# A change to a kernel

A Trainium2 kernel in raw Bass. Each change is traced through the code before it is run; then its result is given, and at the end why.

## The inputs

The reference program's inputs, by name, type and shape:

~~~text
L0_attn_x: float32 [2, 1024, 256]
L0_attn_weight_qkv: float32 [3072, 256]
L0_attn_weight_proj: float32 [256, 2048]
L0_ffn_SU_ug: float32 [256]
L0_ffn_SU_dp: float32 [1024]
L0_ffn_Wscale_ug: float32 [2048]
L0_ffn_Wscale_dp: float32 [256]
L0_ffn_W_up: float32 [1024, 256]
L0_ffn_W_gate: float32 [1024, 256]
L0_ffn_W_down: float32 [256, 1024]
L0_c: float32 [2, 256]
L0_wmod: float32 [256, 1536]
~~~

## The kernel

This version passes the check below. Parts that the changes do not touch are left out, as marked.

~~~python
import numpy as np
import concourse.bass as bass
from concourse import mybir
from contextlib import ExitStack
F32 = mybir.dt.float32
F32R = mybir.dt.float32r
ALU = mybir.AluOpType
ACT = mybir.ActivationFunctionType
AX = mybir.AxisListType
P = 128
B, SEQ, HID = 2, 1024, 256
NKV, QPG, D = 4, 4, 128
INTER = 1024
KH = HID // P
NT = SEQ // P
NM = INTER // P
CH = 512
CT = CH // P
NC_B = SEQ // CH
LP = 2
QB = 32
NQ = P // QB
WIDE = SEQ + P
WHOLE = 2
NP = NT // LP
GW = (QPG + 1) * D
GV = 2 * D
NV = NT // 2
SCALE = float(D) ** -0.5
EPS = 1e-5
MASKED = -1e30
TURNS = B * NKV
NW = NT // 2
WINDOWS = [(NT - 1 - p, p) for p in range(NW)]
HEAD = 3
UNITS = []
for big, small in WINDOWS:
    UNITS += [(big, j) for j in range(HEAD)] + [(small, j) for j in range(small + 1)] + [(big, j) for j in range(HEAD, big + 1)]
NU = len(UNITS)
LAST = {i: max(n for n, u in enumerate(UNITS) if u[0] == i) for i in range(NT)}
SCORED = [i for pair in WINDOWS for i in pair]
FINISHED = [i for big, small in WINDOWS for i in (small, big)]
SA, CA, GA, SB, CB, GB = range(6)
QS = [[("q", h, half) for h in range(QPG)] for half in range(2)]
VS = [("v", 0, n) for n in range(NV)]
CHUNKS_FIRST = [("k", 0, 0)] + QS[0] + [("k", 0, 1)] + QS[1] + VS
CHUNKS_EVEN = [("k", 0, 0), ("k", 0, 1)] + QS[1] + VS + QS[0]
CHUNKS_ODD = [("k", 0, 0), ("k", 0, 1)] + QS[1] + QS[0]
LAG = 2
def chunks(t):
    if t % 2:
        return CHUNKS_ODD
    return CHUNKS_EVEN if t else CHUNKS_FIRST
def window(i):
    return min(i, NT - 1 - i)
CHUNKS_AT = [(4, 4, 3, 3), (3, 3, 2, 2)]
def walk():
    def scores(t, i):
        return [(t, "S", i, h) for h in range(QPG)]
    s7 = scores(0, NT - 1)
    out = [(0, "C", 0, 0), (0, "C", 1, 0), (0, "L0", 0, 0), (0, "C", 2, 0), (0, "LH0", 0, 0), (0, "C", 3, 0), (0, "M", 0, 0)]
    out += [(0, "C", c, 0) for c in (4, 5, 6)] + [(0, "G", 0, 0), (0, "C", 7, 0), (0, "WM", 0, 0), (0, "WP", 0, 0)]
    out += [(0, "C", c, 0) for c in (8, 9, 10, 11)] + [s7[0], (0, "C", 12, 0), s7[1], (0, "C", 13, 0)] + s7[2:]
    for t in range(TURNS):
        s0, s6 = scores(t, 0), scores(t, NT - 2)
        rest = [(t - 1, "Y", i, 0) for i in WINDOWS[-1][::-1]] if t else []
        out += rest[:1] + [(t, "VS", 0, 0)] + s0[3 if t else 0:] + ([s6[0]] if t else []) + rest[1:]
        out += [(t, "WP", 0, 0)] if t else []
        behind, due = [], []
        def value():
            n = behind.pop(0)
            out.append((t, "V", n, 0))
            if due and due[0][0] == 1:
                out.append((t, "Y", due.pop(0)[1], 0))
            for row in due:
                row[0] -= 1
            if n == LAST[UNITS[n][0]]:
                due.append([3 if n >= NU - 3 else 2, UNITS[n][0]])
        for p, pair in enumerate(WINDOWS):
            units = [n for n, u in enumerate(UNITS) if u[0] in pair]
            fill = [[] for _ in units]
            if p + 1 < NW:
                for k, item in enumerate([item for i in WINDOWS[p + 1] for item in scores(t, i)][p == 0 and t > 0:]):
                    fill[k + (p == 0) * (1 if not t else (k > 1) + (k > 2))].append(item)
            elif t + 1 < TURNS:
                left = [(t + 1, "C", c, 0) for c in range(len(chunks(t + 1)))]
                for k, many in enumerate(CHUNKS_AT[(t + 1) % 2]):
                    fill[k] += left[:many]
                    del left[:many]
                for h, item in enumerate(scores(t + 1, NT - 1) + scores(t + 1, 0)[:1]):
                    fill[len(CHUNKS_AT[0]) + h].append(item)
                fill[1].append((t + 1, "WM", 0, 0))
            if p == 1:
                for k, what in ((0, "LF"), (3, "LN"), (5, "L"), (6, "LH"), (7, "LL")):
                    fill[k].append((t, what, 0, 0))
            if p == 2 and t + 1 < TURNS:
                fill[3].append((t, "W", 0, 0))
            if p == 3 and t == 1:
                for k in range(5):
                    fill[k + 3].append((t, "GB", k, 0))
            if t + 1 == TURNS and p > 1:
                fill[2].append((t, "B", p - 2, 0))
            if t + 1 == TURNS and p == 3:
                fill[5].append((t, "H", 0, 0))
            for n, extra in zip(units, fill):
                out += extra[:1] + [(t, "T", n, 0)] + extra[1:]
                behind.append(n)
                if len(behind) > LAG:
                    value()
        while behind:
            if len(behind) == LAG and t + 1 < TURNS:
                value()
                out += scores(t + 1, 0)[1:3]
            value()
        assert [i for _, i in due] == list(WINDOWS[-1][::-1])
    return out + [(TURNS - 1, "Y", i, 0) for i in WINDOWS[-1][::-1]]
WALK = walk()
TURNED = [(t, what, k) for t, what, n, _ in WALK for k in {"T": (n,), "L": (0,)}.get(what, ())]
PIECES = [0, 1, 4, 5, 2, 3]
FIRST = [("P", 0), ("P", 1), ("G", 0), ("P", 2), ("G", 1), ("D", 0), ("P", 3), ("G", 2), ("D", 1), ("P", 4), ("G", 3),
         ("D", 2), ("P", 5), ("G", 4), ("D", 3), ("L", 0), ("G", 5), ("D", 4), ("L", 1), ("G", 6), ("D", 5), ("L", 2),
         ("G", 7), ("L", 3), ("D", 6)]
def halves(i, h):
    n = i * P + (h + 1) * QB if i >= WHOLE else (i + 1) * P
    return (2, n // 2) if n > CH else (1, n)
def build(nc, x_in, wqkv, wv, wproj, wmod, c_cols, wug, wdn, su_ug, su_dp, ws_ug, ws_dp, ident_in, mask_in, had_in, out):
    ctx = ExitStack()
    with ctx:
        def sb(name, shape, dt=F32):
            return ctx.enter_context(nc.sbuf_tensor(name, shape, dt))
        def sem(name):
            return ctx.enter_context(nc.semaphore(name))
# ... lines 133 to 137 left out
        k_hi = sb("k_hi", [P, SEQ], F32R)
        k_lo = sb("k_lo", [P, SEQ], F32R)
        v_hi = sb("v_hi", [P, NT, D], F32R)
        v_lo = sb("v_lo", [P, NT, D], F32R)
        prob = sb("prob", [P, 2, QPG, SEQ + P])
        pt_hi = sb("pt_hi", [P, 3, CH], F32R)
        pt_lo = sb("pt_lo", [P, 3, CH], F32R)
        o_hi = sb("o_hi", [P, 2, CH], F32R)
        o_lo = sb("o_lo", [P, 2, CH], F32R)
        wv_raw = sb("wv_raw", [P, KH, GV])
        w_raw = sb("w_raw", [P, KH, GW])
        w_hi = sb("w_hi", [P, KH, GW], F32R)
        w_lo = sb("w_lo", [P, KH, GW], F32R)
        wp_raw = sb("wp_raw", [P, QPG, HID])
        wp_hi = sb("wp_hi", [P, QPG, HID], F32R)
        wp_lo = sb("wp_lo", [P, QPG, HID], F32R)
        raw_down = sb("raw_down", [P, NM * HID])
        sum_dn, dif_dn = (sb(name, [P, 2, KH, HID])[:, :, :, :] for name in ("sum_down", "dif_down"))
        had_r = [sb(f"had_r{n}", [P, 2 * P], F32R)[:, :] for n in range(2)]
        ga_row = sb("ga_row", [P, B, HID])
        gb_row = sb("gb_row", [P, B, HID])
        ws_row = sb("ws_row", [P, HID])
        cols = sb("cols", [P, 6, KH, B])
        ident = sb("ident", [P, P])
        mask_f = sb("mask_f", [P, SEQ + P - QB])
# ... lines 163 to 179 left out
        def part(start, *shape):
            size = int(np.prod(shape))
            names = "abcd"[:len(shape)]
            return flat[:, start:start + size].rearrange(
                f"p ({' '.join(names)}) -> p {' '.join(names)}", **dict(zip(names, shape)))
        wv_split = sb("wv_split", [P, 2, KH, GV], F32R)
        wv_hi, wv_lo = wv_split[:, 0, :, :], wv_split[:, 1, :, :]
        v_raw = raw_down[:, :].rearrange("p (g j d) -> p g j d", g=2, j=NT)
        xhat = [xhat0, part(0, LP, HID)]
        h32 = [h320, part(512, KH, LP * P)]
        wmod_sb = part(1024, KH, 6 * HID)
        guard_a, guard_b = sum_dn[:, 0, :, :], sum_dn[:, 1, :, :]
        had_f = prob[:, 0, 0, 0:CH].rearrange("p (a n) -> p a n", a=2)
        raw = [prob[:, n // 2, n % 2 * 2:n % 2 * 2 + 2, CH:2 * CH] for n in range(4)]
        raw += [raw_down[:, n * KH * CH:(n + 1) * KH * CH].rearrange("p (k n) -> p k n", k=KH) for n in range(2)]
        raw_dn = raw_down[:, :].rearrange("p (a k o n) -> p a k o n", a=2, k=KH, o=2)
        g32, silu = (prob[:, 0, n * 2:n * 2 + 2, 0:CH] for n in range(2))
        scaled = prob[:, 1, 0, 0:SEQ].rearrange("p (t n) -> p t n", t=CT)
        o_out = prob[:, 1, 2, 0:SEQ].rearrange("p (t n) -> p t n", t=CT)
        raw_hi = [w_hi[:, :, 0:CH], o_hi[:, :, :]]
        raw_lo = [w_lo[:, :, 0:CH], o_lo[:, :, :]]
        wu_hi = q_hi[:, :, :].rearrange("p (k b) n -> p k (b n)", k=KH)
        wu_lo = q_lo[:, :, :].rearrange("p (k b) n -> p k (b n)", k=KH)
        wd_hi = [a[:, :].rearrange("p (m n) -> p m n", m=4) for a in (k_hi, k_lo)]
        wd_lo = [a[:, :, :].rearrange("p m d -> p (m d)").rearrange("p (m n) -> p m n", m=4) for a in (v_hi, v_lo)]
        g_hi, g_lo = pt_hi, pt_lo
        psum = [ctx.enter_context(nc.psum_tensor(f"ps{n}", [P, 2 * CH], F32)) for n in range(4)]
        S = [psum[0], psum[1]]
        T = [psum[2][:, 0:CH], psum[2][:, CH:2 * CH]]
        X = [psum[3][:, 0:CH], psum[3][:, CH:2 * CH]]
        O = [X[(window(i) + (i < CT)) % 2] for i in range(NT)]
# ... lines 211 to 228 left out
        LN_SLOTS = [2, 1, 1]
# ... lines 230 to 232 left out
        s_done, max_done, exp_done = sem("scores_done"), sem("max_done"), sem("exp_done")
# ... lines 234 to 236 left out
        y_done, add_done = sem("y_done"), sem("x_added")
        w_ready, wp_ready = sem("w_ready"), sem("wp_ready")
        raw_s = [sem(f"raw_loaded{n}") for n in range(5)]
        had_s, fly_s = sem("had_loaded"), sem("butterflies")
        rhi_s, rlo_s, fmm_s, fhi_s, wf_ok = (sem("raw_hi_done"), sem("raw_lo_done"), sem("hadamard_done"),
                                             sem("wf_hi"), sem("wf_ready"))
        rlo0_s, rhi1_s = sem("raw_lo_first_done"), sem("raw_hi_second_done")
        gu_s, silu_s, g32_s, ghi_s, g_ok = sem("gate_up_done"), sem("silu_done"), sem("g32_done"), sem("g_hi_done"), sem("g_ready")
        dn_s, scaled_s, fin_s, out_s = sem("down_done"), sem("down_scaled"), sem("out_ready"), [sem(f"out_stored{a}") for a in range(KH)]
        PER_PE = {qkv_done: 12, s_done: 32, t_done: NU, pv_done: NU, y_done: NT}
        PER_ACT = {qkv_hi: 10, v_raw_s: 2, v_hi_s: 2, exp_done: 32, pth_done: NU, oh_done: NT}
        PER_DVE = {qkv_lo: 10, v_lo_s: 2, max_done: 32, ptl_done: NU, ol_done: NT, add_done: NT}
        PER_POOL = {prob_done: 32, rinv_done: 32}
        per = {s.name: n for d in (PER_PE, PER_ACT, PER_DVE, PER_POOL) for s, n in d.items()}
        def this(s, t, k):
            return (t + 1) * per[s.name] + k
        def multiplied(t, c):
            return this(qkv_done, t, c) + t % 2 * 2
        def bank_number(t, c):
            return (c if t == 0 else c - len(chunks(t))) % 4
        def bank(t, c):
            if t == 0 and c >= 8:
                return X[c % 2]
            n = bank_number(t, c)
            return S[n // 2][:, n % 2 * CH:(n % 2 + 1) * CH]
        def nth(t, c):
            return len([x for x in chunks(t)[:c] if (x[0] == "v") == (chunks(t)[c][0] == "v")]) + 1
        def ring(t, what, n=0):
            return T[TURNED.index((t, what, n)) % 2]
        def ring_free(t, what, n=0):
            m = TURNED.index((t, what, n)) - 2
            if m < 0:
                return ln[0]["lo"], NP + LN_SLOTS[0]
            t, what, n = TURNED[m]
            if what == "T":
                return ptl_done, this(ptl_done, t, n + 1)
            return ln[1]["h32"], t + 2
        def evicted(t, c):
            s = v_raw_s if chunks(t)[c][0] == "v" else qkv_lo
            return s, this(s, t, nth(t, c))
        def scored(i, h):
            return SCORED.index(i) * QPG + h + 1
        def place(i):
            return window(i) % 2 * 2 + (i < CT)
        def row(i, h, start=0, stop=None):
            at = WIDE - (i + 1) * P if i >= CT else 0
            return prob[:, window(i) % 2, h, at + start:at + (halves(i, h)[0] * halves(i, h)[1] if stop is None else stop)]
        def query_rows(q):
            return q[:, :, :].rearrange("p h n -> p (h n)")
        def queries(q, i, h):
            return query_rows(q)[:, i * CH + h * P:i * CH + (h + 1) * P]
        def query_chunk(q, h, half):
            part = query_rows(q)[:, half * QPG * CH:(half + 1) * QPG * CH]
            return part.rearrange("p (b h q) -> p b h q", h=QPG, q=QB)[:, :, h, :]
        def by_squares(columns):
            return columns.rearrange("p (b q) -> p b q", q=QB)
        def head_order(columns):
            return columns.rearrange("p (a h q) -> p h a q", a=NQ, h=QPG)
        def by_head(columns):
            return columns.rearrange("p (h a q) -> p h a q", a=NQ, h=QPG)
        def out_slot(i):
            return FINISHED.index(i) % 2
        def score_banks(i, h):
            at = 0 if halves(i, h)[0] == 2 else h // 2 * CH
            return S[h % 2][:, at:at + halves(i, h)[0] * CH]
        def ln_step(r, b, g, slot):
            if r == 1:
                return b * NKV + g, b * -NT + g * LP + NT, b * -1 + 1, b
            n = g * LN_SLOTS[r] + slot
            return n, r // 2 * NT + n * LP, r // 2, r // 2
        W = [X if n == 1 else T for n in range(len(PIECES))]
        def g_slot(m):
            return 2 if m == NM - 1 else m % 2
        def ln_bank(r, b, g, slot):
            if r == 1:
                return ring(b * NKV + g, "L")
            return T[g % 2] if r == 2 else T[slot]
# ... lines 314 to 318 left out
            def load_x(c):
                sp.dma_start(x[:, c * CT:(c + 1) * CT, :],
                             x_in[c * CT:(c + 1) * CT, :, :].rearrange("t p n -> p t n")).then_inc(x_in_s[min(c, NC_B)], 16)
            def load_wmod(n):
                part_n = slice((0, 2, 6)[n] * HID, (0, 2, 6)[n + 1] * HID)
                sp.dma_start(wmod_sb[:, :, part_n], wmod[:, part_n].rearrange("(k p) n -> p k n", p=P)).then_inc(wmod_s[n], 16)
# ... lines 325 to 365 left out
        def _(pool):
# ... lines 367 to 372 left out
            def ln_rstd(r, b, g, slot):
                n = ln_step(r, b, g, slot)[0]
                pool.wait_ge(ln[r]["vare"], n + 1)
                g_.tensor_tensor(rstd[:, slot, :], vare[:, slot, :], mhalf[:, :], ALU.pow).then_inc(ln[r]["rstd"], 1)
            def ln_low(r, b, g, slot):
                n, block, _, _ = ln_step(r, b, g, slot)
                pool.wait_ge(ln[r]["hi"], n + LN_SLOTS[r] + 1)
                at = bass.ds(block * P, LP * P)
                g_.tensor_tensor(h_lo[:, :, at], h32[slot][:, :, :], h_hi[:, :, at].bitcast(F32), ALU.subtract).then_inc(ln[r]["lo"], 1)
            def split_w():
                g_.tensor_scalar(w_hi[:, :, :], w_raw[:, :, :], 1.0, 1.0, ALU.mult, ALU.mult).then_inc(w_hi_s, 1)
            def split_wv(t):
                pool.wait_ge(wvraw_s, (t // 2 + 1) * 16)
                if t:
                    pool.wait_ge(qkv_done, multiplied(t - 1, len(chunks(t - 1))))
                g_.tensor_scalar(wv_hi, wv_raw[:, :, :], 1.0, 1.0, ALU.mult, ALU.mult).then_inc(wv_hi_s, 1)
                pool.wait_ge(wv_hi_s, t // 2 + 1)
                g_.tensor_tensor(wv_lo, wv_raw[:, :, :], wv_hi.bitcast(F32), ALU.subtract).then_inc(wv_ready, 1)
            for r, slots in enumerate(LN_SLOTS):
                if r:
                    pool.sem_inc(ln[r]["lo"], slots)
            pool.wait_ge(pool_self, 1)
            for slot in range(2):
                ln_rstd(0, 0, 0, slot)
            for slot in range(2):
                ln_rstd(0, 0, 1, slot)
            def butterfly(stage):
                w = raw_dn
                if stage == 0:
                    pool.wait_ge(raw_s[4], 16)
                    g_.tensor_tensor(sum_dn, w[:, :, :, 0, :], w[:, :, :, 1, :], ALU.add)
                    g_.tensor_tensor(dif_dn, w[:, :, :, 0, :], w[:, :, :, 1, :], ALU.subtract).then_inc(fly_s, 1)
                else:
                    pool.wait_ge(fly_s, 1)
                    for one, z in enumerate((sum_dn, dif_dn)):
                        g_.tensor_tensor(w[:, 0, :, one, :], z[:, 0, :, :], z[:, 1, :, :], ALU.add)
                        last = g_.tensor_tensor(w[:, 1, :, one, :], z[:, 0, :, :], z[:, 1, :, :], ALU.subtract)
                    last.then_inc(fly_s, 1)
            def scale_wp(t):
                pool.wait_ge(gate_ok, 1)
                pool.wait_ge(wpraw_s, (t + 1) * 16)
                g_.tensor_tensor(wp_raw[:, :, :], wp_raw[:, :, :],
                                 ga_row[:, t // NKV:t // NKV + 1, :].to_broadcast([P, QPG, HID]), ALU.mult).then_inc(wp_scaled, 1)
            def split_wp(t):
                pool.wait_ge(y_done, this(y_done, t, 0))
                pool.wait_ge(wp_scaled, t + 1)
                pool.sem_inc(pool_gate, 1)
                g_.tensor_scalar(wp_hi[:, :, :], wp_raw[:, :, :], 1.0, 1.0, ALU.mult, ALU.mult).then_inc(wp_hi_s, 1)
                pool.wait_ge(wp_hi_s, t + 1)
                g_.tensor_tensor(wp_lo[:, :, :], wp_raw[:, :, :], wp_hi[:, :, :].bitcast(F32), ALU.subtract).then_inc(wp_ready, 1)
            def normalise(t, i, h):
                e = scored(i, h)
                at = place(i)
                pool.wait_ge(exp_done, this(exp_done, t, e))
                g_.tensor_tensor(rinv[:, at, h:h + 1], rsum[:, at, h:h + 1], mone[:, :], ALU.pow).then_inc(rinv_done, 1)
                pool.wait_ge(rinv_done, this(rinv_done, t, e))
                pool.sem_inc(pool_gate, 1)
                if WHOLE <= i < CT and h < NQ - 1:
                    g_.memset(prob[:, window(i) % 2, h, i * P + (h + 1) * QB:(i + 1) * P], 0.0)
                g_.tensor_scalar(row(i, h), row(i, h), rinv[:, at, h:h + 1], 1.0, ALU.mult, ALU.mult).then_inc(prob_done, 1)
            for t, what, n, h in WALK:
                if what == "G":
                    pool.wait_ge(mods_read, 1)
                    for h in range(NQ - 1):
                        last = g_.memset(prob[:, :, h, WIDE - P + (h + 1) * QB:WIDE], 0.0)
# ... lines 438 to 444 left out
                if what == "W":
                    pool.wait_ge(wraw_s, (t + 2) * 16)
                    pool.wait_ge(qkv_done, multiplied(t, len(chunks(t))))
                    split_w()
                    pool.wait_ge(w_hi_s, t + 1)
                    g_.tensor_tensor(w_lo[:, :, :], w_raw[:, :, :], w_hi[:, :, :].bitcast(F32),
                                     ALU.subtract).then_inc(w_ready, 1)
                    if t % 2:
                        split_wv(t + 1)
                if what == "M":
                    split_wv(0)
                if what == "B":
                    butterfly(n)
                if what == "WM":
                    scale_wp(t)
                if what == "WP":
                    split_wp(t)
            def raw_high(n):
                if n >= 2:
                    pool.wait_ge(fmm_s, (n - 1) * KH)
                g_.tensor_scalar(raw_hi[n % 2], raw[PIECES[n]], 1.0, 1.0, ALU.mult, ALU.mult).then_inc(rhi_s, 1)
            pool.wait_ge(raw_s[0], 16)
            raw_high(0)
            pool.wait_ge(rhi_s, 1)
            g_.tensor_tensor(raw_lo[0], raw[0], raw_hi[0].bitcast(F32), ALU.subtract).then_inc(rlo0_s, 1)
            pool.wait_ge(fly_s, 2)
            for n in range(2, len(PIECES)):
                if PIECES[n] < 4:
                    pool.wait_ge(raw_s[PIECES[n]], 16)
                raw_high(n)
            ln_rstd(2, 0, 0, 0)
            for n in range(NP):
                if n + 1 < NP:
                    ln_rstd(2, 0, n + 1, 0)
                ln_low(2, 0, n, 0)
        @block.scalar
        def _(act):
# ... lines 482 to 484 left out
            for r, slots in enumerate(LN_SLOTS):
                act.sem_inc(ln[r]["h32"], slots)
                act.sem_inc(ln[r]["hi"], slots)
            act.dma_start(ident[:, :], ident_in).then_inc(ident_s, 16)
            act.wait_ge(c_s, 16)
            a_.activation(sc[:, 1, :, :], sc[:, 0, :, :], ACT.Exp, scale=-1.0).then_inc(silu_e, 1)
            act.dma_start(su_u[:, :], su_ug).then_inc(small_s, 16)
            act.dma_start(su_d[:, :], su_dp).then_inc(small_s, 16)
            act.dma_start(ws_u[:, :], ws_ug).then_inc(small_s, 16)
            act.dma_start(ws_row[:, :], ws_dp).then_inc(small_s, 16)
            def ln_modulate(r, b, g, slot):
                n, block, batch, which = ln_step(r, b, g, slot)
                shift, gain = SA + 3 * which, CA + 3 * which
                act.wait_ge(ln[r]["lo"], n + 1)
                act.wait_ge(ln[r]["tr"], n + LN_SLOTS[r] + 1)
                for k in range(KH):
                    last = a_.activation(h32[slot][:, k, :], ln_bank(r, b, g, slot)[:, k * LP * P:(k + 1) * LP * P], ACT.Identity,
                                         scale=cols[:, bass.ds(gain, 1), k, bass.ds(batch, 1)].rearrange("p a b -> p (a b)"),
                                         bias=cols[:, bass.ds(shift, 1), k, bass.ds(batch, 1)].rearrange("p a b -> p (a b)"))
                last.then_inc(ln[r]["h32"], 1)
            act.wait_ge(wraw_s, 16)
            a_.activation(w_hi[:, :, :], w_raw[:, :, :], ACT.Copy).then_inc(w_first_s, 1)
            act.wait_ge(mod_ok, 1)
            for slot in range(2):
                ln_modulate(0, 0, 0, slot)
            def v_high(t):
                act.wait_ge(v_raw_s, this(v_raw_s, t // 2 * 2, NV))
                act.wait_ge(pv_done, this(pv_done, t, 0))
                for n in range(2):
                    a_.activation(v_hi[:, 4 * n:4 * n + 4, :], v_raw[:, t % 2, 4 * n:4 * n + 4, :], ACT.Copy).then_inc(v_hi_s, 1)
# ... lines 515 to 528 left out
            def exps():
                while waiting:
                    t, i, h = waiting.pop(0)
                    nb, w = halves(i, h)
                    act.wait_ge(max_done, this(max_done, t, scored(i, h)))
                    a_.activation(row(i, h).rearrange("p (a n) -> p a n", a=nb),
                                  score_banks(i, h).rearrange("p (a n) -> p a n", a=nb)[:, :, 0:w],
                                  ACT.Exp, bias=nmax[:, place(i), h:h + 1], scale=-1.0,
                                  accum_out=rsum[:, place(i), h:h + 1]).then_inc(exp_done, 1)
            for t, what, n, h in WALK:
# ... lines 539 to 552 left out
                if what == "S":
                    exps()
                    waiting.append((t, n, h))
                if what == "T":
                    act.wait_ge(t_done, this(t_done, t, n + 1))
                    a_.activation(pt_hi[:, n % 3, :], ring(t, "T", n), ACT.Copy).then_inc(pth_done, 1)
                    exps()
                if what == "V" and n == LAST[UNITS[n][0]]:
                    i = UNITS[n][0]
                    act.wait_ge(pv_done, this(pv_done, t, n + 1))
                    a_.activation(by_head(o_hi[:, out_slot(i), :]), head_order(O[i]), ACT.Copy).then_inc(oh_done, 1)
            act.wait_ge(small_s, 5 * 16)
            a_.activation(sc[:, 1, :, :], sc[:, 0, :, :], ACT.Silu)
            act.wait_ge(raw_s[1], 16)
            act.wait_ge(y_done, (TURNS + 1) * NT)
            a_.activation(raw_hi[1], raw[1], ACT.Copy).then_inc(rhi1_s, 1)
            def weights_high(n):
                piece = PIECES[n]
                for k in range(KH):
                    act.wait_ge(fmm_s, n * KH + k + 1)
                    if piece < 4:
                        a_.activation(wu_hi[:, k, piece * CH:(piece + 1) * CH], W[n][k], ACT.Identity,
                                      scale=su_u[:, k:k + 1]).then_inc(fhi_s, 1)
                    else:
                        for one in range(2):
                            m = 2 * (piece - 4) + one
                            last = a_.activation(wd_hi[k][:, m, :], W[n][k][:, one * HID:(one + 1) * HID],
                                                 ACT.Identity, scale=su_d[:, 4 * k + m:4 * k + m + 1])
                        last.then_inc(fhi_s, 1)
            def gate(c, m):
                act.wait_ge(g32_s, c * NM + m + 1)
                act.wait_ge(gu_s, c * NM + m + 1)
                a_.activation(silu[:, m % 2, :], S[m % 2][:, 0:CH], ACT.Silu,
                              scale=ws_u[:, NM + m:NM + m + 1]).then_inc(silu_s, 1)
# ... lines 587 to 597 left out
        def _(dve):
# ... lines 599 to 605 left out
            def link(ins):
                count[0] += 1
                ins.then_inc(dve_self, 1)
                dve.wait_ge(dve_self, count[0])
# ... lines 610 to 614 left out
            def guard(dst, tmp1, tmp2):
                link(v_.scalar_tensor_tensor(tmp1, dst, -1.0, dst, ALU.mult, ALU.max))
                link(v_.tensor_scalar(tmp1, tmp1, 0.25, None, ALU.max))
                link(v_.tensor_scalar(tmp2, dst, 0.0, 2.0, ALU.is_ge, ALU.mult))
                return v_.scalar_tensor_tensor(dst, tmp2, -1.0, tmp1, ALU.add, ALU.mult)
# ... lines 620 to 632 left out
            def ln_normalise(r, b, g, slot):
                s = ln[r]
                n, block, _, _ = ln_step(r, b, g, slot)
                dve.wait_ge(s["tr"], n + 1)
                dve.wait_ge(s["rstd"], n + 1)
                for j in range(LP):
                    last = v_.tensor_scalar(xhat[slot][:, j, :], x[:, bass.ds(block + j, 1), :].rearrange("p a n -> p (a n)"),
                                            mv[:, slot, j, 0:1], rstd[:, slot, j:j + 1], ALU.subtract, ALU.mult)
                last.then_inc(s["xhat"], 1)
            def ln_high(r, b, g, slot):
                n, block, _, _ = ln_step(r, b, g, slot)
                dve.wait_ge(ln[r]["h32"], n + LN_SLOTS[r] + 1)
                v_.tensor_copy(h_hi[:, :, block * P:(block + LP) * P], h32[slot][:, :, :]).then_inc(ln[r]["hi"], 1)
            def ln_low(r, b, g, slot):
                n, block, _, _ = ln_step(r, b, g, slot)
                dve.wait_ge(ln[r]["hi"], n + LN_SLOTS[r] + 1)
                at = slice(block * P, (block + LP) * P)
                v_.tensor_tensor(h_lo[:, :, at], h32[slot][:, :, :], h_hi[:, :, at].bitcast(F32), ALU.subtract).then_inc(ln[r]["lo"], 1)
# ... lines 651 to 672 left out
            def modulations():
                dve.wait_ge(mod_mm, 2)
                v_.tensor_copy(ga_row[:, :, :], X[0].rearrange("p (b n) -> p b n", b=B))
                v_.tensor_copy(gb_row[:, :, :], X[1].rearrange("p (b n) -> p b n", b=B))
                v_.tensor_copy(cols[:, SB:CB + 1, :, :],
                               T[1][:, SB * KH * B:(CB + 1) * KH * B].rearrange("p (v k b) -> p v k b", v=2, k=KH)).then_inc(mods_read, 1)
            def gates():
                dve.wait_ge(mods_read, 1)
                dve.wait_ge(small_s, 5 * 16)
                v_.tensor_scalar(cols[:, CB, :, :], cols[:, CB, :, :], 1.0, None, ALU.add).then_inc(mod_ok, 1)
                guard(ga_row[:, :, :], guard_a, guard_b).then_inc(gate_ok, 1)
            def gate_down(k):
                if k == 0:
                    link(v_.scalar_tensor_tensor(guard_a, gb_row[:, :, :], -1.0, gb_row[:, :, :], ALU.mult, ALU.max))
                if k == 1:
                    link(v_.tensor_scalar(guard_a, guard_a, 0.25, None, ALU.max))
                if k == 2:
                    link(v_.tensor_scalar(guard_b, gb_row[:, :, :], 0.0, 2.0, ALU.is_ge, ALU.mult))
                if k == 3:
                    link(v_.scalar_tensor_tensor(gb_row[:, :, :], guard_b, -1.0, guard_a, ALU.add, ALU.mult))
                if k == 4:
                    link(v_.tensor_tensor(gb_row[:, :, :], gb_row[:, :, :], ws_row[:, :].unsqueeze(1).to_broadcast([P, B, HID]),
                                          ALU.mult))
            def chunk(t, c):
                what, h, half = chunks(t)[c]
                span = slice(half * CH, (half + 1) * CH)
                dve.wait_ge(qkv_hi, this(qkv_hi, t, nth(t, c)))
                if what == "k":
                    v_.tensor_tensor(k_lo[:, span], bank(t, c), k_hi[:, span].bitcast(F32), ALU.subtract).then_inc(qkv_lo, 1)
                else:
                    v_.scalar_tensor_tensor(query_chunk(q_lo, h, half), by_squares(bank(t, c)), SCALE,
                                            query_chunk(q_hi, h, half).bitcast(F32), ALU.mult, ALU.subtract).then_inc(qkv_lo, 1)
            def v_low(t):
                for n in range(2):
                    dve.wait_ge(v_hi_s, this(v_hi_s, t, n + 1))
                    v_.tensor_tensor(v_lo[:, 4 * n:4 * n + 4, :], v_raw[:, t % 2, 4 * n:4 * n + 4, :],
                                     v_hi[:, 4 * n:4 * n + 4, :].bitcast(F32), ALU.subtract).then_inc(v_lo_s, 1)
            for t, what, n, h in WALK:
# ... lines 711 to 729 left out
                if what == "LF":
                    dve.wait_ge(x_in_s[2], (B - 1) * NC_B * 16)
                    dve.wait_ge(add_done, this(add_done, t, 0))
                    ln_front(1, t // NKV, t % NKV, 0)
                if what == "LN":
# ... lines 735 to 737 left out
                if what == "S":
                    nb, w = halves(n, h)
                    dve.wait_ge(s_done, this(s_done, t, scored(n, h)))
                    scores = score_banks(n, h).rearrange("p (a n) -> p a n", a=nb)[:, :, 0:w]
                    stop = SEQ if n >= WHOLE else SEQ + P - (h + 1) * QB
# ... lines 743 to 745 left out
                if what == "T":
                    dve.wait_ge(pth_done, this(pth_done, t, n + 1))
                    v_.tensor_tensor(pt_lo[:, n % 3, :], ring(t, "T", n), pt_hi[:, n % 3, :].bitcast(F32),
                                     ALU.subtract).then_inc(ptl_done, 1)
                if what == "V" and n == LAST[UNITS[n][0]]:
                    i = UNITS[n][0]
                    dve.wait_ge(oh_done, this(oh_done, t, FINISHED.index(i) + 1))
                    v_.tensor_tensor(by_head(o_lo[:, out_slot(i), :]), head_order(O[i]), by_head(o_hi[:, out_slot(i), :].bitcast(F32)),
                                     ALU.subtract).then_inc(ol_done, 1)
                if what == "Y":
                    dve.wait_ge(y_done, this(y_done, t, FINISHED.index(n) + 1))
                    tile = x[:, t // NKV * NT + n, :]
                    v_.tensor_tensor(tile, O[n][:, 0:HID], tile, ALU.add).then_inc(add_done, 1)
            def raw_low(n):
                if n == 1:
                    dve.wait_ge(rhi1_s, 1)
                else:
                    dve.wait_ge(rhi_s, n)
                v_.tensor_tensor(raw_lo[n % 2], raw[PIECES[n]], raw_hi[n % 2].bitcast(F32), ALU.subtract).then_inc(rlo_s, 1)
            def weights_low(n):
                piece = PIECES[n]
                for k in range(KH):
                    dve.wait_ge(fhi_s, n * KH + k + 1)
                    if piece < 4:
                        at = slice(piece * CH, (piece + 1) * CH)
                        v_.scalar_tensor_tensor(wu_lo[:, k, at], W[n][k], su_u[:, k:k + 1], wu_hi[:, k, at].bitcast(F32),
                                                ALU.mult, ALU.subtract).then_inc(wf_ok, 1)
                    else:
                        for one in range(2):
                            m = 2 * (piece - 4) + one
                            last = v_.scalar_tensor_tensor(wd_lo[k][:, m, :], W[n][k][:, one * HID:(one + 1) * HID],
                                                           su_d[:, 4 * k + m:4 * k + m + 1], wd_hi[k][:, m, :].bitcast(F32),
                                                           ALU.mult, ALU.subtract)
                        last.then_inc(wf_ok, 1)
            raw_low(1)
            def gated(c, m):
                dve.wait_ge(silu_s, c * NM + m + 1)
                v_.scalar_tensor_tensor(g32[:, m % 2, :], S[m % 2][:, CH:2 * CH], ws_u[:, m:m + 1], silu[:, m % 2, :],
                                        ALU.mult, ALU.mult).then_inc(g32_s, 1)
                dve.wait_ge(g32_s, c * NM + m + 3)
                v_.tensor_copy(g_hi[:, g_slot(m), :], g32[:, m % 2, :]).then_inc(ghi_s, 1)
                dve.wait_ge(ghi_s, c * NM + m + 1)
                v_.tensor_tensor(g_lo[:, g_slot(m), :], g32[:, m % 2, :], g_hi[:, g_slot(m), :].bitcast(F32),
                                 ALU.subtract).then_inc(g_ok, 1)
            def scale_out(c):
                for a in range(KH):
                    dve.wait_ge(dn_s, c * KH + a + 1)
                    v_.tensor_tensor(scaled[:, 2 * a:2 * a + 2, :], X[a].rearrange("p (j n) -> p j n", j=2),
                                     gb_row[:, bass.ds(c // NC_B, 1), :].to_broadcast([P, 2, HID]), ALU.mult).then_inc(scaled_s, 1)
            def finish(c):
                for a in range(KH):
                    dve.wait_ge(scaled_s, (c + 1) * KH + a + 1)
                    dve.wait_ge(out_s[a], (c + 1) * 16)
                    v_.tensor_tensor(o_out[:, 2 * a:2 * a + 2, :], scaled[:, 2 * a:2 * a + 2, :],
                                     x[:, bass.ds(c * CT + 2 * a, 2), :], ALU.add).then_inc(fin_s, 1)
            for what, n in FIRST:
                if what == "P":
# ... lines 803 to 827 left out
        def _(pe):
# ... lines 829 to 831 left out
            def three(dst, w_h, w_l, r_h, r_l, start, stop):
                mm(dst, w_h, r_h, start=start, stop=False)
                mm(dst, w_h, r_l, start=False, stop=False)
                return mm(dst, w_l, r_h, start=False, stop=stop)
            for r, slots in enumerate(LN_SLOTS):
                pe.sem_inc(ln[r]["tr"], slots)
            def modulation(dst, v):
                for k in range(KH):
                    for a in range(KH):
                        last = mm(dst[:, k * B:(k + 1) * B], wmod_sb[:, a, v * HID + k * P:v * HID + (k + 1) * P],
                                  sc[:, 1, a, :], start=a == 0, stop=a == KH - 1)
                return last
            def ln_transpose(r, b, g, slot):
                n = ln_step(r, b, g, slot)[0]
                if r == 0:
                    pe.wait_ge(ln[r]["h32"], n + 1)
                elif r == 2 and n > 0:
                    pe.wait_ge(ln[r]["h32"], n)
                pe.wait_ge(ln[r]["xhat"], n + 1)
                for k in range(KH):
                    for j in range(LP):
                        last = tr(ln_bank(r, b, g, slot)[:, (k * LP + j) * P:(k * LP + j + 1) * P],
                                  xhat[slot][:, j, k * P:(k + 1) * P], ident[:, :])
                last.then_inc(ln[r]["tr"], 1)
# ... lines 856 to 863 left out
            def modulations():
                pe.wait_ge(wmod_s[1], 16)
                pe.wait_ge(ln[0]["h32"], LN_SLOTS[0] + NP)
                for v in (SB, CB):
                    modulation(T[1][:, v * KH * B:(v + 1) * KH * B], v)
                for v, dst in ((GA, X[0]), (GB, X[1])):
                    for b in range(B):
                        for a in range(KH):
                            last = mm(dst[:, b * HID:(b + 1) * HID], scb[:, a, b, :], wmod_sb[:, a, v * HID:(v + 1) * HID],
                                      start=a == 0, stop=a == KH - 1)
                last.then_inc(mod_mm, 1)
# ... lines 875 to 906 left out
            for t, what, n, h in WALK:
# ... lines 908 to 950 left out
                if what == "V":
# ... lines 952 to 955 left out
                    elif j == 0 and i >= CT:
                        pe.wait_ge(add_done, this(add_done, t, 2 * p - 1))
                    elif j == 0:
                        pe.wait_ge(add_done, this(add_done, t, 2 * p))
                    if n == 0:
                        pe.wait_ge(v_lo_s, this(v_lo_s, t, 1))
# ... lines 962 to 966 left out
                if what == "Y":
# ... lines 968 to 971 left out
                    for q in range(QPG):
                        at = slice(q * P, (q + 1) * P)
                        last = three(O[n][:, 0:HID], o_hi[:, out_slot(n), at], o_lo[:, out_slot(n), at],
                                     wp_hi[:, q, :], wp_lo[:, q, :], q == 0, q == QPG - 1)
                    last.then_inc(y_done, 1)
            def weights(n):
                if n == 0:
                    pe.wait_ge(ptl_done, (TURNS + 1) * NU)
                    pe.wait_ge(consts, 1)
                    pe.wait_ge(rlo0_s, 1)
                else:
                    if n > 1:
                        pe.wait_ge(wf_ok, KH * n)
                    pe.wait_ge(rlo_s, n)
                mats = had_r[PIECES[n] // 4]
                plus, minus = mats[:, 0:P], mats[:, P:2 * P]
                for k in range(KH):
                    for src in (0, 1):
                        mat = minus if k and src else plus
                        mm(W[n][k], mat, raw_hi[n % 2][:, src, :], start=not src, stop=False)
                        last = mm(W[n][k], mat, raw_lo[n % 2][:, src, :], start=False, stop=bool(src))
                    last.then_inc(fmm_s, 1)
            def gate_up(c, m):
                pe.wait_ge(g32_s, c * NM + m + 1)
                at = m // 2 * CH + m % 2 * P
                for a in (0, 1):
                    for k in range(KH):
                        col = at + (0 if a else 2 * P)
                        last = three(S[m % 2][:, a * CH:(a + 1) * CH], wu_hi[:, k, col:col + P], wu_lo[:, k, col:col + P],
                                     h_hi[:, k, bass.ds(c * CH, CH)], h_lo[:, k, bass.ds(c * CH, CH)],
                                     k == 0, k == KH - 1)
                last.then_inc(gu_s, 1)
            def down(c, m):
                if m == 0:
                    pe.wait_ge(scaled_s, (c + 1) * KH)
                pe.wait_ge(g_ok, c * NM + m + 1)
                for tile in range(CT):
                    at = slice(tile * P, (tile + 1) * P)
                    last = three(X[tile // 2][:, tile % 2 * HID:(tile % 2 + 1) * HID],
                                 g_hi[:, g_slot(m), at], g_lo[:, g_slot(m), at],
                                 wd_hi[m // 4][:, m % 4, :], wd_lo[m // 4][:, m % 4, :], m == 0 and tile % 2 == 0, m == NM - 1 and tile % 2 == 1)
                    if m == NM - 1 and tile % 2:
                        last.then_inc(dn_s, 1)
            for what, n in FIRST:
                if what == "P":
                    weights(n)
                if what == "G":
                    if n == 0:
                        pe.wait_ge(ln[1]["lo"], TURNS + LN_SLOTS[1])
                    if n % 2 == 0:
                        pe.wait_ge(wf_ok, KH * (PIECES.index(n // 2) + 1))
                    gate_up(0, n)
                if what == "D":
# ... lines 1025 to 1027 left out
                if what == "L":
                    if n == 0:
                        pe.wait_ge(wf_ok, KH * len(PIECES))
                    ln_transpose(2, 0, n, 0)
            with pe.Fori(1, B * NC_B) as c:
# ... lines 1033 to 1042 left out
def kernel(**inputs):
    import concourse.bacc as bacc
    from concourse.bass_utils import run_bass_kernel_spmd
    def get(name):
        return np.asarray(inputs[name])
# ... lines 1048 to 1054 left out
    wdn = get("L0_ffn_W_down").reshape(HID, 2, 2, 2, P)
    wdn = wdn.transpose(4, 2, 1, 3, 0).reshape(P, NM * HID)
    n = np.arange(P)
    had = np.array([[1.0]])
    while len(had) < P:
        had = np.block([[had, had], [had, -had]])
    had = np.concatenate([s * had / n ** 0.5 for n in (HID, INTER) for s in (1, -1)], axis=1).astype(np.float32)
    arrays = {
        "x": x, "wqkv": w, "wv": wv, "wproj": wp, "wmod": get("L0_wmod"),
        "c": get("L0_c").reshape(B, KH, P).transpose(2, 1, 0), "wug": wug, "wdn": wdn,
        "su_ug": get("L0_ffn_SU_ug").reshape(KH, P).T, "su_dp": get("L0_ffn_SU_dp").reshape(NM, P).T,
        "ws_ug": get("L0_ffn_Wscale_ug").reshape(2 * NM, P).T, "ws_dp": np.broadcast_to(get("L0_ffn_Wscale_dp"), (P, HID)),
        "ident": np.eye(P, dtype=np.float32),
# ... lines 1068 to 1073 left out
    for name, a in arrays.items():
        a = np.ascontiguousarray(a)
        feed[f"in_{name}"] = a
        args.append(nc.dram_tensor(f"in_{name}", a.shape, mybir.dt.from_np(a.dtype), kind="ExternalInput").ap())
    args.append(nc.dram_tensor("out_y", (B * NT, P, HID), F32, kind="ExternalOutput").ap())
# ... lines 1079 to 1082 left out
~~~

## The check

Each version is built for the chip and then run in the instruction-level simulator with its race detector on. The run must end, and the outputs must be finite and agree with the reference within bounds. A version can fail by a data race, a semaphore race, a deadlock, NaN or inf, wrong values, a read of memory that it has not written, or a refusal by the build. The simulator fills memory that was never written with NaN and refuses most reads of bytes that still belong to an earlier tile.

## Change 1, to the kernel above

~~~diff
--- before.py
+++ after.py
@@ -98,8 +98,8 @@
             if p == 3 and t == 1:
                 for k in range(5):
                     fill[k + 3].append((t, "GB", k, 0))
-            if t + 1 == TURNS and p > 1:
-                fill[2].append((t, "B", p - 2, 0))
+            if t + 1 == TURNS and p:
+                fill[2 if p < 3 else 0].append((t, "B", p - 1, 0))
             if t + 1 == TURNS and p == 3:
                 fill[5].append((t, "H", 0, 0))
             for n, extra in zip(units, fill):
@@ -117,6 +117,7 @@
 WALK = walk()
 TURNED = [(t, what, k) for t, what, n, _ in WALK for k in {"T": (n,), "L": (0,)}.get(what, ())]
 PIECES = [0, 1, 4, 5, 2, 3]
+SUMMED = [4, 5, 0, 1, 2, 3]
 FIRST = [("P", 0), ("P", 1), ("G", 0), ("P", 2), ("G", 1), ("D", 0), ("P", 3), ("G", 2), ("D", 1), ("P", 4), ("G", 3),
          ("D", 2), ("P", 5), ("G", 4), ("D", 3), ("L", 0), ("G", 5), ("D", 4), ("L", 1), ("G", 6), ("D", 5), ("L", 2),
          ("G", 7), ("L", 3), ("D", 6)]
@@ -153,7 +154,7 @@
         wp_lo = sb("wp_lo", [P, QPG, HID], F32R)
         raw_down = sb("raw_down", [P, NM * HID])
         sum_dn, dif_dn = (sb(name, [P, 2, KH, HID])[:, :, :, :] for name in ("sum_down", "dif_down"))
-        had_r = [sb(f"had_r{n}", [P, 2 * P], F32R)[:, :] for n in range(2)]
+        had_r = [sb(f"had_r{n}", [P, P], F32R)[:, :] for n in range(2)]
         ga_row = sb("ga_row", [P, B, HID])
         gb_row = sb("gb_row", [P, B, HID])
         ws_row = sb("ws_row", [P, HID])
@@ -189,15 +190,17 @@
         h32 = [h320, part(512, KH, LP * P)]
         wmod_sb = part(1024, KH, 6 * HID)
         guard_a, guard_b = sum_dn[:, 0, :, :], sum_dn[:, 1, :, :]
-        had_f = prob[:, 0, 0, 0:CH].rearrange("p (a n) -> p a n", a=2)
+        had_f = prob[:, 0, 0, 0:2 * P].rearrange("p (a n) -> p a n", a=2)
         raw = [prob[:, n // 2, n % 2 * 2:n % 2 * 2 + 2, CH:2 * CH] for n in range(4)]
         raw += [raw_down[:, n * KH * CH:(n + 1) * KH * CH].rearrange("p (k n) -> p k n", k=KH) for n in range(2)]
         raw_dn = raw_down[:, :].rearrange("p (a k o n) -> p a k o n", a=2, k=KH, o=2)
         g32, silu = (prob[:, 0, n * 2:n * 2 + 2, 0:CH] for n in range(2))
         scaled = prob[:, 1, 0, 0:SEQ].rearrange("p (t n) -> p t n", t=CT)
         o_out = prob[:, 1, 2, 0:SEQ].rearrange("p (t n) -> p t n", t=CT)
-        raw_hi = [w_hi[:, :, 0:CH], o_hi[:, :, :]]
-        raw_lo = [w_lo[:, :, 0:CH], o_lo[:, :, :]]
+        in_keys = [a[:, :].rearrange("p (k n) -> p k n", k=KH) for a in (k_hi, k_lo)]
+        raw_hi = [w_hi[:, :, 0:CH], in_keys[0], w_hi[:, :, 0:CH], o_hi[:, :, :], w_hi[:, :, 0:CH], o_hi[:, :, :]]
+        raw_lo = [w_lo[:, :, 0:CH], in_keys[1], w_lo[:, :, 0:CH], o_lo[:, :, :], w_lo[:, :, 0:CH], o_lo[:, :, :]]
+        raw_sum = [z[:, a, :, :].rearrange("p k n -> p (k n)") for z in (sum_dn, dif_dn) for a in range(2)]
         wu_hi = q_hi[:, :, :].rearrange("p (k b) n -> p k (b n)", k=KH)
         wu_lo = q_lo[:, :, :].rearrange("p (k b) n -> p k (b n)", k=KH)
         wd_hi = [a[:, :].rearrange("p (m n) -> p m n", m=4) for a in (k_hi, k_lo)]
@@ -240,7 +243,7 @@
         had_s, fly_s = sem("had_loaded"), sem("butterflies")
         rhi_s, rlo_s, fmm_s, fhi_s, wf_ok = (sem("raw_hi_done"), sem("raw_lo_done"), sem("hadamard_done"),
                                              sem("wf_hi"), sem("wf_ready"))
-        rlo0_s, rhi1_s = sem("raw_lo_first_done"), sem("raw_hi_second_done")
+        rlo01_s, last_fly_s = sem("raw_lo_first_done"), sem("last_butterflies")
         gu_s, silu_s, g32_s, ghi_s, g_ok = sem("gate_up_done"), sem("silu_done"), sem("g32_done"), sem("g_hi_done"), sem("g_ready")
         dn_s, scaled_s, fin_s, out_s = sem("down_done"), sem("down_scaled"), sem("out_ready"), [sem(f"out_stored{a}") for a in range(KH)]
         PER_PE = {qkv_done: 12, s_done: 32, t_done: NU, pv_done: NU, y_done: NT}
@@ -304,6 +307,10 @@
                 return b * NKV + g, b * -NT + g * LP + NT, b * -1 + 1, b
             n = g * LN_SLOTS[r] + slot
             return n, r // 2 * NT + n * LP, r // 2, r // 2
+        def sum_slot(piece):
+            return piece - 4 if piece > 3 else 2 + piece % 2
+        def halves_of(piece):
+            return raw_sum[sum_slot(piece)], raw[piece][:, 1, :]
         W = [X if n == 1 else T for n in range(len(PIECES))]
         def g_slot(m):
             return 2 if m == NM - 1 else m % 2
@@ -408,6 +415,12 @@
                         g_.tensor_tensor(w[:, 0, :, one, :], z[:, 0, :, :], z[:, 1, :, :], ALU.add)
                         last = g_.tensor_tensor(w[:, 1, :, one, :], z[:, 0, :, :], z[:, 1, :, :], ALU.subtract)
                     last.then_inc(fly_s, 1)
+            def last_butterfly(n):
+                a, b = raw[n][:, 0, :], raw[n][:, 1, :]
+                if n < 4:
+                    pool.wait_ge(raw_s[n], 16)
+                g_.tensor_tensor(raw_sum[sum_slot(n)], a, b, ALU.add)
+                g_.tensor_tensor(b, a, b, ALU.subtract).then_inc(last_fly_s, 1)
             def scale_wp(t):
                 pool.wait_ge(gate_ok, 1)
                 pool.wait_ge(wpraw_s, (t + 1) * 16)
@@ -453,8 +466,12 @@
                         split_wv(t + 1)
                 if what == "M":
                     split_wv(0)
-                if what == "B":
+                if what == "B" and n < 2:
                     butterfly(n)
+                if what == "B" and n == 2:
+                    pool.wait_ge(fly_s, 2)
+                    for piece in (4, 5):
+                        last_butterfly(piece)
                 if what == "WM":
                     scale_wp(t)
                 if what == "WP":
@@ -462,15 +479,24 @@
             def raw_high(n):
                 if n >= 2:
                     pool.wait_ge(fmm_s, (n - 1) * KH)
-                g_.tensor_scalar(raw_hi[n % 2], raw[PIECES[n]], 1.0, 1.0, ALU.mult, ALU.mult).then_inc(rhi_s, 1)
-            pool.wait_ge(raw_s[0], 16)
-            raw_high(0)
-            pool.wait_ge(rhi_s, 1)
-            g_.tensor_tensor(raw_lo[0], raw[0], raw_hi[0].bitcast(F32), ALU.subtract).then_inc(rlo0_s, 1)
-            pool.wait_ge(fly_s, 2)
+                if n == 3:
+                    pool.wait_ge(y_done, (TURNS + 1) * NT)
+                pool.wait_ge(last_fly_s, SUMMED.index(PIECES[n]) + 1)
+                for k, z in enumerate(halves_of(PIECES[n])):
+                    last = g_.tensor_scalar(raw_hi[n][:, k, :], z, 1.0, 1.0, ALU.mult, ALU.mult)
+                last.then_inc(rhi_s, 1)
+            for n in range(2):
+                last_butterfly(SUMMED[2 + n])
+                if n:
+                    pool.wait_ge(s_done, this(s_done, TURNS - 1, 32))
+                raw_high(n)
+                pool.wait_ge(rhi_s, n + 1)
+                for k, z in enumerate(halves_of(PIECES[n])):
+                    last = g_.tensor_tensor(raw_lo[n][:, k, :], z, raw_hi[n][:, k, :].bitcast(F32), ALU.subtract)
+                last.then_inc(rlo01_s, 1)
             for n in range(2, len(PIECES)):
                 if PIECES[n] < 4:
-                    pool.wait_ge(raw_s[PIECES[n]], 16)
+                    last_butterfly(PIECES[n])
                 raw_high(n)
             ln_rstd(2, 0, 0, 0)
             for n in range(NP):
@@ -563,9 +589,6 @@
                     a_.activation(by_head(o_hi[:, out_slot(i), :]), head_order(O[i]), ACT.Copy).then_inc(oh_done, 1)
             act.wait_ge(small_s, 5 * 16)
             a_.activation(sc[:, 1, :, :], sc[:, 0, :, :], ACT.Silu)
-            act.wait_ge(raw_s[1], 16)
-            act.wait_ge(y_done, (TURNS + 1) * NT)
-            a_.activation(raw_hi[1], raw[1], ACT.Copy).then_inc(rhi1_s, 1)
             def weights_high(n):
                 piece = PIECES[n]
                 for k in range(KH):
@@ -757,11 +780,10 @@
                     tile = x[:, t // NKV * NT + n, :]
                     v_.tensor_tensor(tile, O[n][:, 0:HID], tile, ALU.add).then_inc(add_done, 1)
             def raw_low(n):
-                if n == 1:
-                    dve.wait_ge(rhi1_s, 1)
-                else:
-                    dve.wait_ge(rhi_s, n)
-                v_.tensor_tensor(raw_lo[n % 2], raw[PIECES[n]], raw_hi[n % 2].bitcast(F32), ALU.subtract).then_inc(rlo_s, 1)
+                dve.wait_ge(rhi_s, n + 1)
+                for k, z in enumerate(halves_of(PIECES[n])):
+                    last = v_.tensor_tensor(raw_lo[n][:, k, :], z, raw_hi[n][:, k, :].bitcast(F32), ALU.subtract)
+                last.then_inc(rlo_s, 1)
             def weights_low(n):
                 piece = PIECES[n]
                 for k in range(KH):
@@ -777,7 +799,6 @@
                                                            su_d[:, 4 * k + m:4 * k + m + 1], wd_hi[k][:, m, :].bitcast(F32),
                                                            ALU.mult, ALU.subtract)
                         last.then_inc(wf_ok, 1)
-            raw_low(1)
             def gated(c, m):
                 dve.wait_ge(silu_s, c * NM + m + 1)
                 v_.scalar_tensor_tensor(g32[:, m % 2, :], S[m % 2][:, CH:2 * CH], ws_u[:, m:m + 1], silu[:, m % 2, :],
@@ -978,19 +999,17 @@
                 if n == 0:
                     pe.wait_ge(ptl_done, (TURNS + 1) * NU)
                     pe.wait_ge(consts, 1)
-                    pe.wait_ge(rlo0_s, 1)
+                if n == 1:
+                    pe.wait_ge(add_done, this(add_done, TURNS - 1, NT))
+                if n < 2:
+                    pe.wait_ge(rlo01_s, n + 1)
                 else:
-                    if n > 1:
-                        pe.wait_ge(wf_ok, KH * n)
-                    pe.wait_ge(rlo_s, n)
-                mats = had_r[PIECES[n] // 4]
-                plus, minus = mats[:, 0:P], mats[:, P:2 * P]
+                    pe.wait_ge(rlo_s, n - 1)
+                    pe.wait_ge(wf_ok, KH * n)
+                mat = had_r[PIECES[n] // 4]
                 for k in range(KH):
-                    for src in (0, 1):
-                        mat = minus if k and src else plus
-                        mm(W[n][k], mat, raw_hi[n % 2][:, src, :], start=not src, stop=False)
-                        last = mm(W[n][k], mat, raw_lo[n % 2][:, src, :], start=False, stop=bool(src))
-                    last.then_inc(fmm_s, 1)
+                    mm(W[n][k], mat, raw_hi[n][:, k, :], start=True, stop=False)
+                    mm(W[n][k], mat, raw_lo[n][:, k, :], start=False, stop=True).then_inc(fmm_s, 1)
             def gate_up(c, m):
                 pe.wait_ge(g32_s, c * NM + m + 1)
                 at = m // 2 * CH + m % 2 * P
@@ -1058,7 +1077,7 @@
     had = np.array([[1.0]])
     while len(had) < P:
         had = np.block([[had, had], [had, -had]])
-    had = np.concatenate([s * had / n ** 0.5 for n in (HID, INTER) for s in (1, -1)], axis=1).astype(np.float32)
+    had = np.concatenate([had / n ** 0.5 for n in (HID, INTER)], axis=1).astype(np.float32)
     arrays = {
         "x": x, "wqkv": w, "wv": wv, "wproj": wp, "wmod": get("L0_wmod"),
         "c": get("L0_c").reshape(B, KH, P).transpose(2, 1, 0), "wug": wug, "wdn": wdn,
~~~

### Trace

1. The diff, hunk by hunk.
 - `walk()`: on the last turn the "B" items become n = 0, 1, 2 at p = 1, 2, 3, in `fill[2]`, `fill[2]`, `fill[0]`.
 - `SUMMED` gives the order of the last butterflies.
 - `had_r` shrinks to [P, P], `had_f` to 2 × 128 columns, and the host matrix to two blocks.
 - `raw_hi`/`raw_lo` become lists of six over `w_*`, `k_*`, `o_*`. `raw_sum` names four 512-column parts of `sum_dn`/`dif_dn`.
 - `rlo0_s`, `rhi1_s` become `rlo01_s`, `last_fly_s`; `sum_slot` and `halves_of` are new.
 - Pool gains `last_butterfly` and does high and low for n = 0, 1.
 - Scalar loses its high split of piece 1, and vector its `raw_low(1)`.
 - PE does two matmuls per k instead of four, with new waits.

2. Arithmetic. The old code gave W[0] = H·src0 + H·src1 and W[1] = H·src0 − H·src1, because `mat = minus if k and src else plus`. The new code forms a+b in `raw_sum` and a−b in `b`, and multiplies each by H. `halves_of` returns (sum, difference) for k = 0, 1, so the results agree. The scales 1/16 and 1/32 are powers of two. `had_r[PIECES[n] // 4]` takes block 0 for pieces 0 to 3 and block 1 for 4 and 5, matching `for n in (HID, INTER)`. The copy into `had_r` and the load of `had_f` are left out; an `a=2` view still separates the two blocks.

3. Shapes. `z[:, a, :, :]` is 2 × 256 = 512 columns, equal to `raw[n][:, 0, :]`. `k_hi` is 1024 columns, seen as 2 × 512. A matmul writes 512 fp32 columns, one bank. Pool operands are all SBUF. SBUF use falls.

4. Walk order. "B" 0 and 1 run the two old stages. "B" 2 at p = 3 waits `fly_s` 2, which stage 1 on the same queue has already been issued to supply. `extra[:1]` places it before the first T of that window, which is harmless.
 Can B 0, now a window earlier, block Pool for ever on `raw_s[4]`? `raw_down` is `v_raw`, whose last readers are `v_high(7)` and `v_low(7)`. `v_high(7)` needs `pv_done` at `this(pv_done, 7, 0)`, all of turn 6, so both can finish near the start of turn 7. The sync queue's load and its preceding waits are left out. No printed line makes that load depend on Pool's work after p = 1, but this cannot be closed fully.

5. Sum buffers. Slots: piece 4 → 0, 5 → 1, 0 and 2 → 2, 1 and 3 → 3. Stage 1 reads all of `sum_dn` and `dif_dn`. `last_butterfly(4)` follows the wait for `fly_s` 2, so those reads are finished and `raw_down` is written. Guard tiles use the same bytes only for `gate_down` on turn 1 and `guard` near the start.
 Piece 2 overwrites slot 2 at n = 4. Who read piece 0's sum? Only Pool's own `raw_high(0)` and its low subtraction. PE issues weights(0) only after `rlo01_s` 1, and `raw_high(2)` waited on its `fmm_s`. Slot 3 has the same protection through weights(1) and `raw_high(3)`.

6. In-place difference. The first operation reads a and b; the second writes b. Both use partitions 0 to 127 on Pool, so on the chip a core meets only its own data, and it finishes its share before starting the next; whether that is order enough for the race detector is left open. The warning about consecutive Pool instructions concerns partitions of a different core. The sum written by the first operation is not an input of the second. Later reads wait on `last_fly_s`.

7. `last_fly_s` values. `SUMMED.index(PIECES[n]) + 1` is 3, 4, 1, 2, 5, 6 for n = 0 to 5. By then Pool has issued 3, 4, 4, 4, 5, 6 butterflies, so each wait can be met. Increments come from Pool alone in order, so no other increment stands in.

8. Pool, n = 0 and 1. `raw_s[0]` and `raw_s[1]` are awaited inside `last_butterfly`, replacing the removed waits. n = 0 writes `w_hi`/`w_lo`, as before. n = 1 writes `k_hi` and `k_lo`. Their last readers are the scores matmuls of turn 7, and Pool waits `this(s_done, 7, 32)` = 288, the final count. Vector's `chunk` read of `k_hi` comes before those matmuls. `rhi_s` 1 and 2 precede the low parts, and `rlo01_s` counts 1 and 2.

9. Do the key tiles collide with `wd_hi`, which is also `k_hi` and `k_lo`? Scalar's `weights_high(2)` writes them after `fmm_s` 2·2 + 0 + 1 = 5. weights(1) supplies counts 3 and 4, and matmuls complete in program order, so both its reads of the key tiles are over. The first `down` reads them later, after `wf_ok`. This holds.

10. n ≥ 2. `raw_high(2)` waits `fmm_s` 2, after weights(0) read `w_*`. `raw_high(3)` waits `fmm_s` 4 and `y_done` 72, which covers the last Y reads of `o_hi`/`o_lo`. n = 4 waits 6 and n = 5 waits 8, each past weights(n−2). Vector's `raw_low(n)` waits `rhi_s` n+1: now all n increment it, so 3 means n = 2. The high wait also protects the low tile written there.

11. PE waits. weights(2) wants `rlo_s` 1, given by `raw_low(2)`; weights(5) wants 4. Vector's calls in the FIRST loop are partly left out. The old initial call was `raw_low(1)`, so the remaining calls must supply n = 2 to 5, consistent with the old waits rlo_s = 2 to 5. The new totals are one less, exactly n−1.
 weights(1) writes X, where the last Y result was read by vector. The old order came from `raw_low(1)` after the adds. The new `pe.wait_ge(add_done, this(add_done, TURNS - 1, NT))` asks for 72, all turns plus the seed offset, and replaces it. The T banks for n = 0 keep `ptl_done`. weights(2) waits `wf_ok` 4, after weights_low(0) and its high part read T.

12. Removed scalar waits. `y_done` there protected only `o_hi`. `weights_high(0)` writes `wu_hi` in `q_hi` after `fmm_s` 1, behind all scores on PE. `silu` shares `prob[:, 0]` columns 0 to 511, disjoint from `raw[0]` and `raw[1]`, and `gate` keeps its waits.

13. Cycle search at the tail. Pool's n = 0, 1 need loads and `s_done`; PE weights(0) and (1) need those plus `add_done`. Pool n = 2 needs `fmm_s` 2; vector `raw_low(2)` needs Pool; PE weights(2) needs vector and `wf_ok` 4. Pool n = 3 needs `fmm_s` 4, supplied before weights(2). No cycle appears. `scaled` overlays only `raw[2][:, 0, :]`, which Pool's `last_butterfly(2)` reads, but vector waits `rhi_s` 5 in `raw_low(4)` before its own `scale_out`, and Pool's `raw_high(4)`, which gives that count, is behind `last_fly_s` 5.

14. Weighing. No fault is found. The riskiest access is piece 1 in `k_hi`/`k_lo`, closed by the `s_done` wait before it and `act.wait_ge(fmm_s, n * KH + k + 1)` after it. The residue is the unseen load of `raw_down` before the earlier B 0 and the unseen `had_f` handling. The forecast is a pass.

Verdict before the run: it passes the check (chance of passing: 83 in 100).

### Result

The version passed the check.

## Why change 1 passed

A near version failed with a data race:

~~~text
PsumBankConflict: PSUM bank conflict (core 0): PE WRITE(ps3) and the earlier DVE READ(ps3) both use PSUM bank 6, partitions 0-31, and nothing orders them: the earlier instruction is DVE instruction #1146 and engine PE is only synchronized with DVE instructions through #1145.
Prior Instruction I-5139 : DVE TensorTensor wait:S[y_done]>=71 out=[dt.float32@x_set+2816:[[4096, 128], [1, 256]]] in=[dt.float32@ps3_set:[[1024, 128], [1, 256]], dt.float32@x_set+2816:[[4096, 128], [1, 256]]] op=AluOpType.add  update:S[x_added]++1
[cut]
~~~

From that version to this one:

~~~diff
--- before.py
+++ after.py
@@ -1000,4 +1000,6 @@
                     pe.wait_ge(ptl_done, (TURNS + 1) * NU)
                     pe.wait_ge(consts, 1)
+                if n == 1:
+                    pe.wait_ge(add_done, this(add_done, TURNS - 1, NT))
                 if n < 2:
                     pe.wait_ge(rlo01_s, n + 1)
~~~

The place most easily broken is PSUM under `weights(1)`. `W` gives it `X`, the halves of `psum[3]`, where the last "Y" results also lie. Vector reads those in `v_.tensor_tensor(tile, O[n][:, 0:HID], tile, ALU.add)`.

In the kernel before the change, PE waited for `rlo_s` 1. That came from vector's `raw_low(1)`, queued after the adds. The change moves that split to Pool, whose `rlo01_s` depends on `s_done`, `last_fly_s`, `rhi_s` and loads, but not on the adds.

The new order is `pe.wait_ge(add_done, this(add_done, TURNS - 1, NT))`, value 8·8 + 8 = 72, which all adds must reach.

The near version differs only by lacking these lines. Its message names the add that waits for `y_done` 71 and touches `x_set+2816`. That is tile 2816/256 = 11, so turn 7, n = 3, and `O[3]` is `X[0]`, bank 6. PE is synchronized with vector only through #1145, and the add is #1146. The printed text does not identify the PE write; it is likely the first matmul of `weights(1)`.

The deciding rule, two engines on one bank and quadrant with nothing ordering them, is stated by the message and by the Trainium skill's PSUM page, which says that the chip raises a collision error. No chip run is shown.

The trace in hindsight. The forecast was right. Step 11 decided it: it found that the old order came from `raw_low(1)` after the adds and that the `add_done` wait for 72 replaces it. Step 14 called the key tiles the riskiest access, while the near version broke in `X`.



Step 4 left the load of `raw_down` open, and step 2 the copy into `had_r`. Step 11 inferred vector's `raw_low` calls for n = 2 to 5 from left-out lines. The pass shows that these held in the simulator. The waits before the writes to the key tiles in steps 8 and 9 are printed, but the `wf_ok` wait that step 9 names before the first `down` stands in left-out lines.

To carry over. When a split moves from one engine to another, list what the old semaphore also ordered through its engine's queue, such as vector's last PSUM reads before `raw_low(1)`, and check that a new wait covers each before PE rewrites the bank.
